# A change to a kernel

A Trainium2 kernel in raw Bass. Each change is traced through the code before it is run; then its result is given, and at the end why.

## The inputs

From the reference program:

~~~python
kernel_name = 'mk_lm_tower_d1_tok_ids768_r4_a3f2ce'
~~~

The reference program's inputs, by name, type and shape:

~~~text
x: int32 [8, 256]
L0_tok_emb: float32 [8000, 192]
L0_tok_Wq: float32 [64, 192]
L0_tok_bq: float32 [192]
L0_tok_Wk: float32 [64, 192]
L0_tok_bk: float32 [192]
L0_tok_Wv: float32 [64, 192]
L0_tok_bv: float32 [192]
L0_tok_Wf: float32 [192, 192]
L0_tok_bf: float32 [192]
L0_tok_g1: float32 [192]
L0_tok_b1: float32 [192]
L0_tok_g2: float32 [192]
L0_tok_b2: float32 [192]
L0_attn_Wq: float32 [192, 192]
L0_attn_Wk: float32 [192, 192]
L0_attn_Wv: float32 [192, 192]
L0_attn_Wo: float32 [192, 192]
L0_attn_proj: float32 [64, 16]
L0_ffn_ln1_g: float32 [192]
L0_ffn_ln1_b: float32 [192]
L0_ffn_qkv_w: float32 [192, 576]
L0_ffn_qkv_b: float32 [576]
L0_ffn_proj_w: float32 [192, 192]
L0_ffn_proj_b: float32 [192]
L0_ffn_ln2_g: float32 [192]
L0_ffn_ln2_b: float32 [192]
L0_ffn_gate_w: float32 [192, 8]
L0_ffn_w1: float32 [8, 192, 768]
L0_ffn_b1: float32 [8, 768]
L0_ffn_w2: float32 [8, 768, 192]
L0_ffn_b2: float32 [8, 192]
~~~

## The kernel

This version passes the check below. Parts that the changes do not touch are left out, as marked.

~~~python
from contextlib import ExitStack
import numpy as np
import concourse.bass as bass
from concourse import mybir
F32 = mybir.dt.float32
BF16 = mybir.dt.bfloat16
I32 = mybir.dt.int32
ALU = mybir.AluOpType
ACT = mybir.ActivationFunctionType
AX = mybir.AxisListType.X
B, S, D, V = 8, 256, 192, 8000
T = B * S
H, HD = 12, 16
G, J = 3, 4
DC = D // 3
C1 = D - 128
M = 64
E, HID = 8, 768
HT = HID // 128
NT = T // 128
QT_ = S // 128
CH = 512
NCH = T // CH
LAYERS = 2
LAYER_LINKS = 84
STEPS = B * G
BN_EPS, LN_EPS, RF_EPS = 1e-5, 1e-5, 1e-4
class Chain:
    def __init__(self, eng, sem):
        self.eng, self.sem, self.base, self.k = eng, sem, 0, 0
    def put(self, ins):
        ins.then_inc(self.sem, 1)
        self.k += 1
    def wait(self):
        self.eng.wait_ge(self.sem, self.base + self.k)
    def link(self, ins):
        self.put(ins)
        self.wait()
    def enter(self, i, per):
        saved = self.base, self.k
        self.base, self.k = i * per + self.base + self.k, 0
        return saved, per
    def leave(self, mark, turns):
        (base, k), per = mark
        assert self.k == per, (self.k, per)
        self.base, self.k = base, k + turns * per
def build(nc, a, out):
    with ExitStack() as ctx:
        def sb(name, shape, dt=F32):
            return ctx.enter_context(nc.sbuf_tensor(name, shape, dt))
        def sem(name):
            return ctx.enter_context(nc.semaphore(name))
        PS = ctx.enter_context(nc.psum_tensor("PS", [128, 8, CH], F32))
        ident = sb("ident", [128, 128])
        perm_o = sb("perm_o", [128, 64])
        perm_s = sb("perm_s", [128, 64])
        head_ones = sb("head_ones", [128, J])
        pos = sb("pos", [128, QT_, D])
        expert_no = sb("expert_no", [128, E])
        mean_w = sb("mean_w", [128, 128])
        ones12 = sb("ones12", [H, 128])
        tok_wq = sb("tok_wq", [128, G, J, 32])
# ... lines 63 to 109 left out
        oT0, oT1 = nT0, nT1
        in0 = sb("in0", [128, 2, S])
        in1 = sb("in1", [C1 + 1, 2, S])
        carved = [0]
        def carve(n, dt=F32):
            flat = w2_s[:].rearrange("p e t d -> p (e t d)")[:, carved[0]:carved[0] + n]
            carved[0] += n
            assert carved[0] <= E * HT * D
            return flat if dt == F32 else flat.bitcast(dt)
        QT = carve(2 * S).rearrange("p (k q) -> p k q", k=2)
        KT = carve(2 * S).rearrange("p (k q) -> p k q", k=2)
        QTb = carve(S, BF16).rearrange("p (k q) -> p k q", k=2)
        KTb = carve(S, BF16).rearrange("p (k q) -> p k q", k=2)
        VA = carve(G * QT_ * J * 32).rearrange("p (g t j d) -> p g t j d", g=G, t=QT_, j=J)
        rmax = carve(QT_ * J * 32).rearrange("p (t j d) -> p t j d", t=QT_, j=J)
        FW = QT_ * H * M
        early = w1_1_all[:].rearrange("p e n -> p (e n)")
        P = early[:, 0:8 * QT_ * S].rearrange("p (n j t q) -> p n j t q", n=4, j=2, t=QT_)
        KP, QP = (early[:, n * FW:(n + 1) * FW].rearrange("p (t h m) -> p t h m", t=QT_, h=H) for n in range(2))
        QPT = early[:, 2 * FW:3 * FW].rearrange("p (t q n) -> p t q n", t=QT_, n=128)
        QK = early[:, 3 * FW:4 * FW].rearrange("p (g k q) -> p g k q", g=G, k=2)
        OS = carve(2 * S).rearrange("p (k q) -> p k q", k=2)
        rsum = carve(S)
        on = carve(S)
        stats = sb("stats", [128, 2, NCH, 6])
        mv = sb("mv", [128, 2, 2])
        eps_t = sb("eps_t", [128, 1])
        bn_s = sb("bn_s", [128, 3, 2])
        HB = sb("HB", [128, 2, HT, CH])
        sq = HB[:, 1, 0:4].rearrange("p (k c) q -> p k c q", k=2)
        rstd = HB[:, 1, 4:6]
        SQ = carve(G * 2 * S).rearrange("p (g k q) -> p g k q", g=G, k=2)
        VB = carve(QT_ * H * (HD + 1)).rearrange("p (t h d) -> p t h d", t=QT_, h=H)
# ... lines 143 to 146 left out
        CTX = carve(H * (HD + 1)).rearrange("p (q h d) -> p q h d", q=H // 2, h=2)
# ... lines 148 to 152 left out
        lg = sb("lg", [128, NT, E])
        gt = sb("gt", [128, 6, NT, E])
        gs = sb("gs", [128, 6, NT])
        gT_b = sb("gT_b", [E, S])
        names = """const_in weights_in moe_in pad_done out_done
            idx_ready pool_set pool_turn dve_step emb_sum emb_ps emb_ev h_ready
            in_ready proj_ps qkv_ev cast_done smax_ps smax_red mT_ps aug_done st_ps p_ready av_ps os_ev dn_ps o_done
            bn_var bn_root bn1_done ffn_ps lnm_ps ln_cent ln_sq lnv_ps ln_root ln_norm ln_aff
            rf_v rf_vev rf_qk rf_qkev rf_diag rf_diagev rf_dd rf_fmax rf_stT rf_std rf_stb rf_sub rf_exp rf_eps rf_ctx rf_ctxev
            rf_qpT rf_qpTev rf_out rf_o rf_oT rf_oTev rf_y rf_done
            xp_ps x2_done res_done lg_ps lg_ev lgT_ps gate_arg gate_exp gates_done gT_ps gT_ev
            fin_in fin_ps fin_cp fin_ev up_ps hid_ready down_ps y_done""".split()
        s = {n: sem(n) for n in names}
        rows_in = [sem(f"rows_in{b}") for b in range(B)]
        ctx.enter_context(nc.allow_non_contiguous_dma(reason="small vectors laid onto partitions once"))
        block = ctx.enter_context(nc.Block())
        consts = [(ident, a["c_ident"]), (perm_o, a["c_perm_o"]), (perm_s, a["c_perm_s"]), (head_ones, a["c_head_ones"]),
                  (pos, a["c_pos"].rearrange("(t p) d -> p t d", p=128)), (expert_no, a["c_expert_no"]),
                  (tok_idx, a["x"].rearrange("b (t p) -> p (b t)", p=128))]
        pads = []
        def by_head(w):
            return w.rearrange("c (g j d) -> c g j d", g=G, j=J)
        heads = []
        for w, src, lo, n, r0 in ((tok_wq, a["L0_tok_Wq"], 0, DC, 0), (tok_wk, a["L0_tok_Wk"], 0, DC, DC),
                                  (rf_wq0, a["L0_attn_Wq"], 0, 128, 0), (rf_wq1, a["L0_attn_Wq"], 128, C1, 0),
                                  (rf_wk0, a["L0_attn_Wk"], 0, 128, 0), (rf_wk1, a["L0_attn_Wk"], 128, C1, 0)):
# ... lines 179 to 181 left out
        for w, part, lo, n in ((ff_wq0, 0, 0, 128), (ff_wq1, 0, 128, C1), (ff_wk0, 1, 0, 128), (ff_wk1, 1, 128, C1)):
            for g in range(G):
                heads.append((w[0:n, g, :, 0:HD], by_head(qkv_w[:, part * D:(part + 1) * D])[lo:lo + n, g]))
        def bias_cols(t, v):
            return [(t[32 * j:32 * j + HD, :], v.rearrange("(g j d) -> j d g", g=G, j=J)[j]) for j in range(J)]
# ... lines 187 to 190 left out
        def row(v):
            return v.rearrange("(a d) -> a d", a=1)
        def cols(t, k, v):
            return [(t[:, k, 0:1], v[0:128].rearrange("(p a) -> p a", a=1)),
                    (t[0:C1, k, 1:2], v[128:D].rearrange("(p a) -> p a", a=1))]
# ... lines 196 to 209 left out
        moe = [(w1_0[:], a["L0_ffn_w1"][:, 0:128, :].rearrange("e c n -> c e n")),
               (b1_s[:], a["L0_ffn_b1"].rearrange("e (t p) -> p e t", p=128)),
               (b2_s[:], a["L0_ffn_b2"])]
        late = [(w1_1, a["L0_ffn_w1"][:, 128:D, :].rearrange("e c n -> c e n"))]
        late += [(w2_s[:, e], a["L0_ffn_w2"][e].rearrange("(t p) d -> p t d", p=128)) for e in range(E)]
        zeroed = [tok_wq, tok_wk, rf_wq0, rf_wq1, rf_wk0, rf_wk1, ff_wq0, ff_wq1, ff_wk0, ff_wk1, rf_proj, tok_qb, ff_qb]
        MEMSETS = len(zeroed) + 11
        WEIGHTS_IN = 16 * (len(plain) + len(heads))
        @block.sync
        def _(sp):
            for dst, src in consts:
                sp.dma_start(dst[:], src).then_inc(s["const_in"], 16)
            sp.dma_start(tok_kb[:], a["c_kones"]).then_inc(s["pad_done"], 16)
            sp.dma_start(ff_kb[:], a["c_kones"]).then_inc(s["pad_done"], 16)
            for dst, src in plain:
                sp.dma_start(dst, src).then_inc(s["weights_in"], 16)
            sp.wait_ge(s["pad_done"], 32)
            sp.wait_ge(s["pool_set"], MEMSETS)
            for dst, src in heads:
                sp.dma_start(dst, src).then_inc(s["weights_in"], 16)
            for dst, src in moe:
                sp.dma_start(dst, src).then_inc(s["moe_in"], 16)
            sp.wait_ge(s["o_done"], (LAYERS + 1) * STEPS)
            for dst, src in late:
                sp.dma_start(dst, src).then_inc(s["moe_in"], 16)
            sp.wait_ge(s["y_done"], 4 + NCH * 4 * E)
            sp.dma_start(out.rearrange("b (t p) d -> p (b t) d", p=128), rows[:]).then_inc(s["out_done"], 16)
            sp.wait_ge(s["out_done"], 16)
        @block.gpsimd
        def _(pool):
            k = 0
            for t in zeroed:
                nc.gpsimd.memset(t[:], 0.0).then_inc(s["pool_set"], 1)
                k += 1
            for t, v in ((mean_w[:], 1.0 / D), (ones12[:], 1.0), (eps_t[:], BN_EPS), (VA, 1.0), (VB, 1.0), (rmax, 0.0),
                         (hT1[C1:, :], 1.0), (nT1[C1:, :], 1.0), (CTX, 0.0),
                         (bn_g[64:, :, 1:2], 0.0), (bn_b[64:, :, 1:2], 0.0)):
                pool.wait_ge(s["pool_set"], k)
                nc.gpsimd.memset(t, v).then_inc(s["pool_set"], 1)
                k += 1
            assert k == MEMSETS
            pool.wait_ge(s["idx_ready"], 1)
            for t in range(NT):
                pool.indirect_dma_start(rows[:, t, :], None, a["L0_tok_emb"],
                                        bass.IndirectOffsetOnAxis(ap=idx_a[:, t:t + 1], axis=0)).then_inc(rows_in[t // QT_], 16)
            def then(value, name):
                pool.wait_ge(s[name], value)
                pool.sem_inc(s["pool_turn"], 1)
            def copy_in(src0, src1, b, slot):
                cols = bass.ds(b * S, S)
                nc.gpsimd.tensor_copy(in0[:, slot, :], src0[:, cols]).then_inc(s["in_ready"], 1)
                nc.gpsimd.tensor_copy(in1[:, slot, :], src1[:, cols]).then_inc(s["in_ready"], 1)
            def attention(src0, src1, s0):
                def turn(c, i):
                    then(3 * s0 + 18 * i + (3 * c + 2), "qkv_ev")
                    nc.gpsimd.tensor_copy(QTb[:, c % 2, :], QT[:, c % 2, :]).then_inc(s["cast_done"], 1)
                    nc.gpsimd.tensor_copy(KTb[:, c % 2, :], KT[:, c % 2, :]).then_inc(s["cast_done"], 1)
                    if c % G == 0 and c // G + 1 < B:
                        copy_in(src0, src1, 2 * i + c // G + 1, (c // G + 1) % 2)
                copy_in(src0, src1, 0, 0)
                for c in range(3):
                    turn(c, 0)
                with pool.Fori(0, 3) as i:
                    for c in range(3, 9):
                        turn(c, i)
                for c in range(21, STEPS):
                    turn(c, 0)
            with pool.Fori(0, LAYERS) as l:
                then(l + 1, "h_ready")
                attention(hT0, hT1, l * STEPS)
            pool.wait_ge(s["ln_norm"], 2 * NCH)
            with pool.Fori(0, B) as b:
                then(b * 2 + 1, "rf_done")
                copy_in(nT0, nT1, b, 0)
            pool.wait_ge(s["ln_aff"], 2 * NCH)
            attention(nT0, nT1, LAYERS * STEPS)
            pool.wait_ge(s["res_done"], 2)
            pool.wait_ge(s["gT_ev"], 1)
            with pool.Fori(0, B) as b:
                then(b + 1, "fin_ps")
                cols = bass.ds(b * S, S)
                nc.gpsimd.tensor_copy(in0[:, 0, :], hT0[:, cols]).then_inc(s["fin_in"], 1)
                nc.gpsimd.tensor_copy(in1[0:C1, 0, :], hT1[0:C1, cols]).then_inc(s["fin_in"], 1)
                nc.gpsimd.tensor_copy(gT_b[:], gatesT[:, cols]).then_inc(s["fin_in"], 1)
        @block.tensor
        def _(pe):
            pe.sem_inc(s["fin_ps"], 1)
            pe.sem_inc(s["down_ps"], 8)
            pe.wait_ge(s["const_in"], 16 * len(consts))
            for b in range(B):
                pe.wait_ge(s["emb_sum"], b + 1)
                if b >= 4:
                    pe.wait_ge(s["emb_ev"], 2 * (b - 3))
                for t in range(QT_):
                    pe.transpose(PS[:, 2 * (b % 4), 128 * t:128 * t + 128], rows[:, QT_ * b + t, 0:128], ident[:])
                    last = pe.transpose(PS[0:C1, 2 * (b % 4) + 1, 128 * t:128 * t + 128], rows[:, QT_ * b + t, 128:D],
                                        ident[:])
                last.then_inc(s["emb_ps"], 1)
            def proj(c, step, wq, wk, wv, batch2):
                g, pb = c % G, (c // G) % 2
                if c % G == 0:
                    pe.wait_ge(s["in_ready"], batch2)
                if c > 0:
                    pe.wait_ge(s["qkv_ev"], 3 * step)
                ins = (in0[:, pb, :], in1[:, pb, :])
                for w, lo in ((wq, 0), (wk, S)):
                    for n, (wt, ch) in enumerate(w):
                        pe.matmul(PS[:, 6, lo:lo + S], wt[:, g].rearrange("c j d -> c (j d)"),
                                  ins[ch][0:wt.shape[0]], start=n == 0, stop=n == len(w) - 1)
                if c > 2:
                    pe.wait_ge(s["os_ev"], step - 2)
                for t in range(QT_):
                    for n, (wt, ch) in enumerate(wv):
                        last = pe.matmul(PS[:, 7, S + 64 * t:S + 64 * t + 64],
                                         ins[ch][0:wt.shape[0], 128 * t:128 * t + 128],
                                         wt[:, 64 * g:64 * g + 64], start=n == 0, stop=n == len(wv) - 1)
                last.then_inc(s["proj_ps"], 1)
            def smax(c, step):
                p = c % 2
                pe.wait_ge(s["cast_done"], 2 * (step + 1))
                for j in range(J):
                    if j == 0 and c > 0:
                        pe.wait_ge(s["aug_done"], step)
                    if j == 1 and c > 2:
                        pe.wait_ge(s["o_done"], step - 2)
                    if j >= 2:
                        pe.wait_ge(s["smax_red"], 4 * step + j - 1)
                    for t in range(QT_):
                        last = pe.matmul(PS[:, 4 + j % 2, S * t:S * t + S],
                                         QTb[32 * j:32 * j + 32, p, 128 * t:128 * t + 128],
                                         KTb[32 * j:32 * j + 32, p, :], start=True, stop=True)
                    last.then_inc(s["smax_ps"], 1)
            def turn_max(c, step):
                pe.wait_ge(s["smax_red"], 4 * (step + 1))
                for t in range(QT_):
                    last = pe.transpose(PS[:, 4, 128 * t:128 * t + 128], rmax[:, t].rearrange("p j d -> p (j d)"),
                                        ident[:])
                last.then_inc(s["mT_ps"], 1)
            def scores(c, step):
                p = c % 2
                pe.wait_ge(s["aug_done"], step + 1)
                for h in range(2):
                    if c > 0:
                        pe.wait_ge(s["p_ready"], 2 * step + h - 1)
                    for t in range(QT_):
                        for j in (2 * h, 2 * h + 1):
                            last = pe.matmul(PS[:, j, S * t:S * t + S],
                                             KT[32 * j:32 * j + 32, p, 128 * t:128 * t + 128],
                                             QT[32 * j:32 * j + 32, p, :], start=True, stop=True)
                    last.then_inc(s["st_ps"], 1)
            def weigh(c, step):
                if c > 0:
                    pe.wait_ge(s["os_ev"], step)
                pe.wait_ge(s["p_ready"], 2 * (step + 1))
                pe.wait_ge(s["qkv_ev"], 3 * step + 3 * (min(c + 2, STEPS - 1) - c + 1))
                for j in range(J):
                    for t in range(QT_):
                        last = pe.matmul(PS[32 * j:32 * j + 32, 7, 0:S], VA[:, c % G, t, j, :],
                                         P[:, 2 * (c % 2) + j // 2, j % 2, t, :], start=t == 0, stop=t == QT_ - 1,
                                         skip_group_check=True)
                last.then_inc(s["av_ps"], 1)
            def dense(c, step):
                lo = 64 * (c % G % 2)
                pe.wait_ge(s["os_ev"], step + 1)
                if c == STEPS - 1:
                    pe.wait_ge(s["o_done"], step)
                pe.matmul(PS[lo:lo + 64, 5, 0:S], perm_o[:], OS[:, c % 2, :], start=True, stop=True)
                pe.matmul(PS[lo:lo + 64, 5, S:2 * S], perm_s[:], OS[:, c % 2, :], start=True, stop=True)\
                  .then_inc(s["dn_ps"], 1)
            def attention(s0, b0, wq, wk, wv):
                def pj(c, i):
                    proj(c, s0 + 6 * i + c, wq, wk, wv, 2 * (b0 + 2 * i + c // G + 1))
                def turn(c, i):
                    step = s0 + 6 * i + c
                    scores(c, step)
                    if c + 1 < STEPS:
                        smax(c + 1, step + 1)
                    if c > 0:
                        weigh(c - 1, step - 1)
                    if c + 2 < STEPS:
                        pj(c + 2, i)
                    if c + 1 < STEPS:
                        turn_max(c + 1, step + 1)
                    if c > 0:
                        dense(c - 1, step - 1)
                pj(0, 0)
                pj(1, 0)
                smax(0, s0)
                turn_max(0, s0)
                for c in range(3):
                    turn(c, 0)
                with pe.Fori(0, 3) as i:
                    for c in range(3, 9):
                        turn(c, i)
                for c in range(21, STEPS):
                    turn(c, 0)
                weigh(STEPS - 1, s0 + STEPS - 1)
                dense(STEPS - 1, s0 + STEPS - 1)
            def linear(w0, w1, x0, x1, done):
                for c in range(NCH):
                    cs = slice(CH * c, CH * c + CH)
                    for k, (lo, n) in enumerate(((0, 128), (128, C1))):
                        pe.matmul(PS[0:n, 2 * c + k, :], w0[:, lo:lo + n], x0[:, cs], start=True, stop=False)
                        pe.matmul(PS[0:n, 2 * c + k, :], w1[:, lo:lo + n], x1[:, cs], start=False, stop=True)\
                          .then_inc(s[done], 1)
            def layer_norm(x0, x1, y0, y1, n, src_ready=None):
                if src_ready:
                    pe.wait_ge(s[src_ready[0]], src_ready[1])
                for c in range(NCH):
                    cs = slice(CH * c, CH * c + CH)
                    pe.matmul(PS[:, c, :], mean_w[:], x0[:, cs], start=True, stop=False)
                    pe.matmul(PS[:, c, :], mean_w[0:C1, :], x1[0:C1, cs], start=False, stop=True).then_inc(s["lnm_ps"], 1)
                for c in range(NCH):
                    pe.wait_ge(s["ln_sq"], 2 * (n * NCH + c + 1))
                    pe.matmul(PS[:, 4 + c, :], mean_w[:], sq[:, c % 2, 0, :], start=True, stop=False)
                    pe.matmul(PS[:, 4 + c, :], mean_w[0:C1, :], sq[0:C1, c % 2, 1, :], start=False, stop=True)\
                      .then_inc(s["lnv_ps"], 1)
            pe.wait_ge(s["weights_in"], WEIGHTS_IN)
            pe.wait_ge(s["pool_set"], MEMSETS)
            with pe.Fori(0, LAYERS) as l:
                attention(l * STEPS, l * B, [(tok_wq, 0)], [(tok_wk, 0)], [(tok_wv, 1)])
# ... lines 431 to 434 left out
            with pe.Fori(0, B) as b:
                pe.wait_ge(s["in_ready"], b * 2 + IN0 + 2)
                pe.wait_ge(s["rf_done"], b * 2 + 1)
                for t in range(QT_):
# ... lines 439 to 539 left out
            def up(c, cs, e):
                for m in range(HT):
                    k = HT * e + m
                    pe.wait_ge(s["hid_ready"], c * (E * HT) + (k + 1))
                    pe.matmul(PS[:, k % 4, :], w1_0[:, e, 128 * m:128 * m + 128], nT0[:, cs], start=True, stop=False)
                    pe.matmul(PS[:, k % 4, :], w1_1[:, e, 128 * m:128 * m + 128], nT1[0:C1, cs], start=False, stop=True)\
                      .then_inc(s["up_ps"], 1)
            def down(c, e):
                pe.wait_ge(s["hid_ready"], c * (E * HT) + (HT * (e + 1) + 4))
                for q in range(4):
                    pe.wait_ge(s["y_done"], c * (4 * E) + (4 * e + q + 1))
                    for m in range(HT):
                        last = pe.matmul(PS[:, 4 + q, 0:D], HB[:, e % 2, m, 128 * q:128 * q + 128], w2_s[:, e, m, :],
                                         start=m == 0, stop=m == HT - 1)
                    last.then_inc(s["down_ps"], 1)
# ... lines 555 to 563 left out
        def _(act):
            act.sem_inc(s["hid_ready"], 4)
            act.wait_ge(s["pool_set"], MEMSETS)
            for b in range(B):
                act.wait_ge(s["emb_ps"], b + 1)
                nc.scalar.copy(hT0[:, S * b:S * b + S], PS[:, 2 * (b % 4), 0:S]).then_inc(s["emb_ev"], 1)
                nc.scalar.copy(hT1[0:C1, S * b:S * b + S], PS[0:C1, 2 * (b % 4) + 1, 0:S]).then_inc(s["emb_ev"], 1)
            def exps(c, step, scale):
                for h in range(2):
                    act.wait_ge(s["st_ps"], 2 * step + (h + 1))
                    nc.scalar.activation(P[:, 2 * (c % 2) + h].rearrange("p j t q -> p (j t q)"),
                                         PS[:, 2 * h:2 * h + 2, :].rearrange("p b q -> p (b q)"), ACT.Exp,
                                         scale=scale).then_inc(s["p_ready"], 1)
            def read_out(c, step):
                act.wait_ge(s["av_ps"], step + 1)
                nc.scalar.copy(OS[:, c % 2, :], PS[:, 7, 0:S]).then_inc(s["os_ev"], 1)
            def qkv(c, step, func, qb, kb):
                g = c % G
                act.wait_ge(s["proj_ps"], step + 1)
                nc.scalar.activation(QT[:, c % 2, :], PS[:, 6, 0:S], func, bias=qb[:, g:g + 1]).then_inc(s["qkv_ev"], 1)
                nc.scalar.activation(KT[:, c % 2, :], PS[:, 6, S:2 * S], func, bias=kb[:, g:g + 1]).then_inc(s["qkv_ev"], 1)
                nc.scalar.activation(VA[:, g, :, :, 0:HD],
                                     PS[:, 7, S:S + 128].rearrange("p (t j d) -> p t j d", t=QT_, j=J), func)\
                  .then_inc(s["qkv_ev"], 1)
            def attention(s0, func, qb, kb, scale):
                def turn(c, i):
                    step = s0 + 6 * i + c
                    exps(c, step, scale)
                    if c > 0:
                        read_out(c - 1, step - 1)
                    if c + 2 < STEPS:
                        qkv(c + 2, step + 2, func, qb, kb)
                qkv(0, s0, func, qb, kb)
                qkv(1, s0 + 1, func, qb, kb)
                for c in range(3):
                    turn(c, 0)
                with act.Fori(0, 3) as i:
                    for c in range(3, 9):
                        turn(c, i)
                for c in range(21, STEPS):
                    turn(c, 0)
                read_out(STEPS - 1, s0 + STEPS - 1)
            def layer_norm(y0, y1, n, aff=None):
                for c in range(NCH):
                    cs = slice(CH * c, CH * c + CH)
                    act.wait_ge(s["ln_cent"], 2 * (n * NCH + c + 1))
                    if c >= 2:
                        act.wait_ge(s["lnv_ps"], n * NCH + c - 1)
                    nc.scalar.activation(sq[:, c % 2, 0, :], y0[:, cs], ACT.Square).then_inc(s["ln_sq"], 1)
                    nc.scalar.activation(sq[0:C1, c % 2, 1, :], y1[0:C1, cs], ACT.Square).then_inc(s["ln_sq"], 1)
                for c in range(NCH):
                    act.wait_ge(s["lnv_ps"], n * NCH + c + 1)
                    if c >= 2:
                        act.wait_ge(s["ln_norm"], 2 * (n * NCH + c - 1))
                    nc.scalar.activation(rstd[:, c % 2, :], PS[:, 4 + c, :], ACT.Sqrt, bias=eps_t[:, 0:1])\
                      .then_inc(s["ln_root"], 1)
                if aff is not None:
                    for c in range(NCH):
                        cs = slice(CH * c, CH * c + CH)
                        act.wait_ge(s["ln_norm"], 2 * (n * NCH + c + 1))
                        nc.scalar.activation(y0[:, cs], y0[:, cs], ACT.Identity, bias=ln_b[:, aff, 0:1],
                                             scale=ln_g[:, aff, 0:1]).then_inc(s["ln_aff"], 1)
                        nc.scalar.activation(y1[0:C1, cs], y1[0:C1, cs], ACT.Identity, bias=ln_b[0:C1, aff, 1:2],
                                             scale=ln_g[0:C1, aff, 1:2]).then_inc(s["ln_aff"], 1)
# ... lines 628 to 635 left out
            with act.Fori(0, B) as b:
# ... lines 637 to 639 left out
                for g, bank in enumerate((6, 3, 4)):
                    act.wait_ge(s["rf_qk"], b * 3 + (g + 1))
                    for dst, func in ((QK, ACT.Copy), (SQ, ACT.Square)):
                        nc.scalar.activation(dst[:, g].rearrange("p k q -> p (k q)"), PS[:, bank, :], func,
                                             scale=float(HD) ** -0.25).then_inc(s["rf_qkev"], 1)
                for k, X in enumerate((KP, QP)):
                    act.wait_ge(s["rf_sub"], b * 2 + (k + 1))
# ... lines 647 to 658 left out
                act.wait_ge(s["rf_oT"], b + 1)
                nc.scalar.copy(obT0[:], PS[:, 6, 0:S]).then_inc(s["rf_oTev"], 1)
                nc.scalar.copy(obT1[:], PS[0:C1, 6, S:2 * S]).then_inc(s["rf_oTev"], 1)
            layer_norm(xT0, xT1, 1)
            layer_norm(nT0, nT1, 2, 0)
            attention(LAYERS * STEPS, ACT.Identity, ff_qb, ff_kb, float(HD) ** -0.5)
            layer_norm(nT0, nT1, 3, 1)
            for c in range(NCH):
                act.wait_ge(s["lg_ps"], c + 1)
                nc.scalar.copy(lgT[:, CH * c:CH * c + CH], PS[0:E, c, :]).then_inc(s["lg_ev"], 1)
            act.wait_ge(s["gate_arg"], 1)
            nc.scalar.activation(gs[:, 2, :], gs[:, 2, :], ACT.Exp).then_inc(s["gate_exp"], 1)
            act.wait_ge(s["gT_ps"], 1)
            nc.scalar.copy(gatesT, PS[0:E, 0:4, :].rearrange("p b q -> p (b q)")).then_inc(s["gT_ev"], 1)
            with act.Fori(0, B) as b:
                act.wait_ge(s["fin_ps"], b + 2)
                nc.scalar.copy(rows[:, bass.ds(b * QT_, QT_), :], PS[:, 5:7, D:2 * D]).then_inc(s["fin_cp"], 1)
            with act.Fori(0, NCH) as c:
                for e in range(E):
# ... lines 678 to 685 left out
        def _(dve):
# ... lines 687 to 690 left out
            tt, ts_, stt = nc.vector.tensor_tensor, nc.vector.tensor_scalar, nc.vector.scalar_tensor_tensor
            dve.wait_ge(s["const_in"], 16 * len(consts))
            ch.link(ts_(idx_b[:], tok_idx[:], 0, V, ALU.is_lt, ALU.mult))
            ch.link(tt(idx_b[:], idx_b[:], tok_idx[:], ALU.add))
            ts_(idx_a[:], idx_b[:], 0, V - 1, ALU.max, ALU.min).then_inc(s["idx_ready"], 1)
            for b in range(B):
                dve.wait_ge(rows_in[b], 32)
# ... lines 698 to 704 left out
            def maxima(c, step):
                for j in range(J):
                    dve.wait_ge(s["smax_ps"], 4 * step + (j + 1))
                    nc.vector.tensor_reduce(rmax[:, :, j, HD], PS[:, 4 + j % 2, :].rearrange("p (t k) -> p t k", t=QT_),
                                            AX, ALU.max).then_inc(s["smax_red"], 1)
                dve.wait_ge(s["mT_ps"], step + 1)
                q = QT[:, c % 2, :]
                tt(q, q, PS[:, 4, 0:S], ALU.subtract).then_inc(s["aug_done"], 1)
            def normalise(c, step, b, add):
                g = c % G
                lo, cols = 64 * (g % 2), bass.ds(b * S, S)
                rs = slice(lo, lo + 64)
                dve.wait_ge(s["dn_ps"], step + 1)
                ch.link(nc.vector.reciprocal(rsum[rs, :], PS[rs, 5, S:2 * S]))
                if add:
                    dst = (hT0, hT1)[g // 2][rs, cols]
                    ch.link(tt(on[rs, :], PS[rs, 5, 0:S], rsum[rs, :], ALU.mult))
                    tt(dst, dst, on[rs, :], ALU.add).then_inc(s["o_done"], 1)
                else:
                    tt((oT0, oT1)[g // 2][rs, cols], PS[rs, 5, 0:S], rsum[rs, :], ALU.mult).then_inc(s["o_done"], 1)
            def attention(s0, add):
                def turn(c, i):
                    step = s0 + 6 * i + c
                    if c + 1 < STEPS:
                        maxima(c + 1, step + 1)
                    if c > 0:
                        normalise(c - 1, step - 1, 2 * i + (c - 1) // G, add)
                maxima(0, s0)
                for c in range(3):
                    turn(c, 0)
                per = 12 if add else 6
                with dve.Fori(0, 3) as i:
                    mark = ch.enter(i, per)
                    for c in range(3, 9):
                        turn(c, i)
                    ch.leave(mark, 3)
                for c in range(21, STEPS):
                    turn(c, 0)
                normalise(STEPS - 1, s0 + STEPS - 1, B - 1, add)
            def batch_norm(n, done, roots):
# ... lines 745 to 749 left out
                ch.put(nc.vector.memset(mv[C1:, 1, :], 0.0))
                nc.vector.bn_aggr(mv[:, 0, :], stats[:, 0].rearrange("p c k -> p (c k)")).then_inc(s["bn_var"], 1)
                nc.vector.bn_aggr(mv[0:C1, 1, :], stats[0:C1, 1].rearrange("p c k -> p (c k)")).then_inc(s["bn_var"], 1)
                scale, shift, part = bn_s[:, 0, :], bn_s[:, 1, :], bn_s[:, 2, :]
                dve.wait_ge(s["bn_root"], roots)
# ... lines 755 to 759 left out
                ts_(hT1[0:C1, :], hT1[0:C1, :], bn_s[0:C1, 0, 1:2], bn_s[0:C1, 1, 1:2], ALU.mult, ALU.add)\
                    .then_inc(s[done], 1)
            def add_linear(x0, x1, ps, at):
                for c in range(NCH):
                    cs = slice(CH * c, CH * c + CH)
                    dve.wait_ge(s[ps], at + (2 * c + 2))
                    for k, (x, n) in enumerate(((x0, 128), (x1, C1))):
                        yield tt(x[0:n, cs], x[0:n, cs], PS[0:n, 2 * c + k, :], ALU.add)
            def layer_norm(x0, x1, y0, y1, n):
                for c in range(NCH):
                    cs = slice(CH * c, CH * c + CH)
                    dve.wait_ge(s["lnm_ps"], n * NCH + c + 1)
                    tt(y0[:, cs], x0[:, cs], PS[:, c, :], ALU.subtract).then_inc(s["ln_cent"], 1)
                    tt(y1[0:C1, cs], x1[0:C1, cs], PS[0:C1, c, :], ALU.subtract).then_inc(s["ln_cent"], 1)
                for c in range(NCH):
                    cs = slice(CH * c, CH * c + CH)
                    dve.wait_ge(s["ln_root"], n * NCH + c + 1)
                    ch.link(nc.vector.reciprocal(rstd[:, c % 2, :], rstd[:, c % 2, :]))
                    tt(y0[:, cs], y0[:, cs], rstd[:, c % 2, :], ALU.mult).then_inc(s["ln_norm"], 1)
                    tt(y1[0:C1, cs], y1[0:C1, cs], rstd[0:C1, c % 2, :], ALU.mult).then_inc(s["ln_norm"], 1)
            dve.wait_ge(s["weights_in"], WEIGHTS_IN)
# ... lines 781 to 797 left out
                def wide(v):
                    return v[:, :, None].broadcast_to([128, QT_ * H, M])
# ... lines 800 to 835 left out
            for ins in add_linear(xT0, xT1, "xp_ps", 0):
                ins.then_inc(s["x2_done"], 1)
            dve.wait_ge(s["x2_done"], 2 * NCH)
            layer_norm(xT0, xT1, nT0, nT1, 3)
            tt(hT0[:], hT0[:], xT0[:], ALU.add).then_inc(s["res_done"], 1)
            tt(hT1[0:C1, :], hT1[0:C1, :], xT1[:], ALU.add).then_inc(s["res_done"], 1)
            def by_token(v):
                return v[:, :, None].broadcast_to([128, NT, E])
# ... lines 844 to 847 left out
            for n in range(2):
# ... lines 849 to 854 left out
                if n == 0:
                    ch.link(stt(gt[:, 2], pick, -3e38, lg[:], ALU.mult, ALU.add))
                    logits = gt[:, 2]
            tt(gs[:, 2, :], gs[:, 1, :], gs[:, 0, :], ALU.subtract).then_inc(s["gate_arg"], 1)
            dve.wait_ge(s["gate_exp"], 1)
            ch.link(ts_(gs[:, 4, :], gs[:, 2, :], 1.0, None, ALU.add))
# ... lines 861 to 873 left out
                        dve.wait_ge(s["down_ps"], c * (4 * E) + (4 * e + q + 9))
                        r = rows[:, bass.ds(c * 4 + q, 1), :]
                        stt(r, PS[:, 4 + q, 0:D], gt[:, 5, bass.ds(c * 4 + q, 1), e], r, ALU.mult, ALU.add)\
                            .then_inc(s["y_done"], 1)
def constants():
    c = {"c_ident": np.eye(128, dtype=np.float32)}
    po, ps = np.zeros((128, 64), np.float32), np.zeros((128, 64), np.float32)
    for j in range(J):
        for d in range(HD):
            po[32 * j + d, HD * j + d] = 1
            ps[32 * j + HD, HD * j + d] = 1
    c["c_perm_o"], c["c_perm_s"] = po, ps
    ho = np.zeros((128, J), np.float32)
    kones = np.zeros((128, G), np.float32)
    for j in range(J):
        ho[32 * j:32 * j + HD, j] = 0.5
        kones[32 * j + HD, :] = 1
    c["c_head_ones"], c["c_kones"] = ho, kones
    p, i = np.meshgrid(np.arange(S), np.arange(D // 2))
    pe = np.zeros((S, D), dtype=np.float32)
    pe[:, ::2] = np.sin(p / 2500 ** (2 * i / D)).T
    pe[:, 1::2] = np.cos(p / 2500 ** (2 * i / D)).T
    c["c_pos"] = pe
    c["c_expert_no"] = np.tile(np.arange(E, dtype=np.float32), (128, 1))
    return c
def kernel(**inputs):
# ... lines 900 to 906 left out
    for name, v in given.items():
# ... lines 908 to 910 left out
        aps[name] = nc.dram_tensor(f"in_{name}", v.shape, mybir.dt.from_np(v.dtype), kind="ExternalInput").ap()
    out = nc.dram_tensor("out_0", (B, S, D), F32, kind="ExternalOutput").ap()
# ... lines 913 to 916 left out
~~~

## The check

Each version is built for the chip and then run in the instruction-level simulator with its race detector on. The run must end, and the outputs must be finite and agree with the reference within bounds. A version can fail by a data race, a semaphore race, a deadlock, NaN or inf, wrong values, a read of memory that it has not written, or a refusal by the build. The simulator fills memory that was never written with NaN and refuses most reads of bytes that still belong to an earlier tile. The race detector takes semaphore waits and drains, with what follows from them, as order. Queue order serves between TensorE's matmuls and transposes, except in the row-tile case below; on another engine it does not order a compute instruction's write after an earlier compute instruction's read, whatever the distance. It also counts as data races, when nothing orders them, two engines on one PSUM bank and 32-partition quadrant, reads included; two matmuls from different row tiles of one tiling mode into one bank and quadrant; and two Pool instructions in which different Q7 cores both read or both write the same 16 partitions, the cores being counted from each operand's start partition. A wait on an engine's compute instruction covers its earlier compute instructions. Most reads of SBUF or PSUM bytes last written under another tensor's name are refused, padding included.

## Change 1, to the kernel above

~~~diff
--- before.py
+++ after.py
@@ -52,8 +52,8 @@
             return ctx.enter_context(nc.semaphore(name))
         PS = ctx.enter_context(nc.psum_tensor("PS", [128, 8, CH], F32))
         ident = sb("ident", [128, 128])
-        perm_o = sb("perm_o", [128, 64])
-        perm_s = sb("perm_s", [128, 64])
+        half_ones = sb("half_ones", [128, 2, 2, HD])
+        head_mask = sb("head_mask", [128, J])
         head_ones = sb("head_ones", [128, J])
         pos = sb("pos", [128, QT_, D])
         expert_no = sb("expert_no", [128, E])
@@ -119,7 +119,8 @@
         QT = carve(2 * S).rearrange("p (k q) -> p k q", k=2)
         KT = carve(2 * S).rearrange("p (k q) -> p k q", k=2)
         QTb = carve(S, BF16).rearrange("p (k q) -> p k q", k=2)
-        KTb = carve(S, BF16).rearrange("p (k q) -> p k q", k=2)
+        QM = carve(2 * J * S).rearrange("p (k j q) -> p k j q", k=2, j=J)
+        KMb = carve(J * S, BF16).rearrange("p (k j q) -> p k j q", k=2, j=J)
         VA = carve(G * QT_ * J * 32).rearrange("p (g t j d) -> p g t j d", g=G, t=QT_, j=J)
         rmax = carve(QT_ * J * 32).rearrange("p (t j d) -> p t j d", t=QT_, j=J)
         FW = QT_ * H * M
@@ -128,7 +129,6 @@
         KP, QP = (early[:, n * FW:(n + 1) * FW].rearrange("p (t h m) -> p t h m", t=QT_, h=H) for n in range(2))
         QPT = early[:, 2 * FW:3 * FW].rearrange("p (t q n) -> p t q n", t=QT_, n=128)
         QK = early[:, 3 * FW:4 * FW].rearrange("p (g k q) -> p g k q", g=G, k=2)
-        OS = carve(2 * S).rearrange("p (k q) -> p k q", k=2)
         rsum = carve(S)
         on = carve(S)
         stats = sb("stats", [128, 2, NCH, 6])
@@ -156,7 +156,7 @@
         gT_b = sb("gT_b", [E, S])
         names = """const_in weights_in moe_in pad_done out_done
             idx_ready pool_set pool_turn dve_step emb_sum emb_ps emb_ev h_ready
-            in_ready proj_ps qkv_ev cast_done smax_ps smax_red mT_ps aug_done st_ps p_ready av_ps os_ev dn_ps o_done
+            in_ready proj_ps v_ps qkv_ev cast_done smax_ps smax_red mT_ps aug_done st_ps p_ready av_ps o_done
             bn_var bn_root bn1_done ffn_ps lnm_ps ln_cent ln_sq lnv_ps ln_root ln_norm ln_aff
             rf_v rf_vev rf_qk rf_qkev rf_diag rf_diagev rf_dd rf_fmax rf_stT rf_std rf_stb rf_sub rf_exp rf_eps rf_ctx rf_ctxev
             rf_qpT rf_qpTev rf_out rf_o rf_oT rf_oTev rf_y rf_done
@@ -166,7 +166,7 @@
         rows_in = [sem(f"rows_in{b}") for b in range(B)]
         ctx.enter_context(nc.allow_non_contiguous_dma(reason="small vectors laid onto partitions once"))
         block = ctx.enter_context(nc.Block())
-        consts = [(ident, a["c_ident"]), (perm_o, a["c_perm_o"]), (perm_s, a["c_perm_s"]), (head_ones, a["c_head_ones"]),
+        consts = [(ident, a["c_ident"]), (head_mask, a["c_head_mask"]), (head_ones, a["c_head_ones"]),
                   (pos, a["c_pos"].rearrange("(t p) d -> p t d", p=128)), (expert_no, a["c_expert_no"]),
                   (tok_idx, a["x"].rearrange("b (t p) -> p (b t)", p=128))]
         pads = []
@@ -213,7 +213,7 @@
         late = [(w1_1, a["L0_ffn_w1"][:, 128:D, :].rearrange("e c n -> c e n"))]
         late += [(w2_s[:, e], a["L0_ffn_w2"][e].rearrange("(t p) d -> p t d", p=128)) for e in range(E)]
         zeroed = [tok_wq, tok_wk, rf_wq0, rf_wq1, rf_wk0, rf_wk1, ff_wq0, ff_wq1, ff_wk0, ff_wk1, rf_proj, tok_qb, ff_qb]
-        MEMSETS = len(zeroed) + 11
+        MEMSETS = len(zeroed) + 15
         WEIGHTS_IN = 16 * (len(plain) + len(heads))
         @block.sync
         def _(sp):
@@ -241,7 +241,8 @@
             for t in zeroed:
                 nc.gpsimd.memset(t[:], 0.0).then_inc(s["pool_set"], 1)
                 k += 1
-            for t, v in ((mean_w[:], 1.0 / D), (ones12[:], 1.0), (eps_t[:], BN_EPS), (VA, 1.0), (VB, 1.0), (rmax, 0.0),
+            for t, v in ((mean_w[:], 1.0 / D), (ones12[:], 1.0), (eps_t[:], BN_EPS), (VA, 0.0), (QM, 0.0), (VB, 1.0), (rmax, 0.0), (half_ones[:], 0.0),
+                         (half_ones[:, 0, 0], 1.0), (half_ones[:, 1, 1], 1.0),
                          (hT1[C1:, :], 1.0), (nT1[C1:, :], 1.0), (CTX, 0.0),
                          (bn_g[64:, :, 1:2], 0.0), (bn_b[64:, :, 1:2], 0.0)):
                 pool.wait_ge(s["pool_set"], k)
@@ -263,7 +264,9 @@
                 def turn(c, i):
                     then(3 * s0 + 18 * i + (3 * c + 2), "qkv_ev")
                     nc.gpsimd.tensor_copy(QTb[:, c % 2, :], QT[:, c % 2, :]).then_inc(s["cast_done"], 1)
-                    nc.gpsimd.tensor_copy(KTb[:, c % 2, :], KT[:, c % 2, :]).then_inc(s["cast_done"], 1)
+                    nc.gpsimd.tensor_tensor(KMb[:, c % 2], KT[:, c % 2, :][:, None, :].broadcast_to([128, J, S]),
+                                            head_mask[:, :, None].broadcast_to([128, J, S]), ALU.mult)\
+                      .then_inc(s["cast_done"], 1)
                     if c % G == 0 and c // G + 1 < B:
                         copy_in(src0, src1, 2 * i + c // G + 1, (c // G + 1) % 2)
                 copy_in(src0, src1, 0, 0)
@@ -305,7 +308,7 @@
                     last = pe.transpose(PS[0:C1, 2 * (b % 4) + 1, 128 * t:128 * t + 128], rows[:, QT_ * b + t, 128:D],
                                         ident[:])
                 last.then_inc(s["emb_ps"], 1)
-            def proj(c, step, wq, wk, wv, batch2):
+            def proj(c, step, wq, wk, batch2):
                 g, pb = c % G, (c // G) % 2
                 if c % G == 0:
                     pe.wait_ge(s["in_ready"], batch2)
@@ -314,30 +317,35 @@
                 ins = (in0[:, pb, :], in1[:, pb, :])
                 for w, lo in ((wq, 0), (wk, S)):
                     for n, (wt, ch) in enumerate(w):
-                        pe.matmul(PS[:, 6, lo:lo + S], wt[:, g].rearrange("c j d -> c (j d)"),
+                        last = pe.matmul(PS[:, 6, lo:lo + S], wt[:, g].rearrange("c j d -> c (j d)"),
                                   ins[ch][0:wt.shape[0]], start=n == 0, stop=n == len(w) - 1)
-                if c > 2:
-                    pe.wait_ge(s["os_ev"], step - 2)
+                last.then_inc(s["proj_ps"], 1)
+            def proj_v(c, step, wv):
+                g, pb = c % G, (c // G) % 2
+                ins = (in0[:, pb, :], in1[:, pb, :])
+                if c == 1:
+                    pe.wait_ge(s["qkv_ev"], 3 * step)
+                if c > 1:
+                    pe.wait_ge(s["smax_red"], 4 * step)
                 for t in range(QT_):
                     for n, (wt, ch) in enumerate(wv):
-                        last = pe.matmul(PS[:, 7, S + 64 * t:S + 64 * t + 64],
+                        last = pe.matmul(PS[:, 5, 64 * t:64 * t + 64],
                                          ins[ch][0:wt.shape[0], 128 * t:128 * t + 128],
                                          wt[:, 64 * g:64 * g + 64], start=n == 0, stop=n == len(wv) - 1)
-                last.then_inc(s["proj_ps"], 1)
+                last.then_inc(s["v_ps"], 1)
             def smax(c, step):
                 p = c % 2
                 pe.wait_ge(s["cast_done"], 2 * (step + 1))
                 for j in range(J):
                     if j == 0 and c > 0:
-                        pe.wait_ge(s["aug_done"], step)
-                    if j == 1 and c > 2:
-                        pe.wait_ge(s["o_done"], step - 2)
+                        pe.wait_ge(s["aug_done"], 4 * step)
+                    if j == 1:
+                        pe.wait_ge(s["qkv_ev"], 3 * step + (3 if c > 0 else 6))
                     if j >= 2:
                         pe.wait_ge(s["smax_red"], 4 * step + j - 1)
                     for t in range(QT_):
                         last = pe.matmul(PS[:, 4 + j % 2, S * t:S * t + S],
-                                         QTb[32 * j:32 * j + 32, p, 128 * t:128 * t + 128],
-                                         KTb[32 * j:32 * j + 32, p, :], start=True, stop=True)
+                                         QTb[:, p, 128 * t:128 * t + 128], KMb[:, p, j, :], start=True, stop=True)
                     last.then_inc(s["smax_ps"], 1)
             def turn_max(c, step):
                 pe.wait_ge(s["smax_red"], 4 * (step + 1))
@@ -347,38 +355,34 @@
                 last.then_inc(s["mT_ps"], 1)
             def scores(c, step):
                 p = c % 2
-                pe.wait_ge(s["aug_done"], step + 1)
                 for h in range(2):
                     if c > 0:
                         pe.wait_ge(s["p_ready"], 2 * step + h - 1)
                     for t in range(QT_):
                         for j in (2 * h, 2 * h + 1):
-                            last = pe.matmul(PS[:, j, S * t:S * t + S],
-                                             KT[32 * j:32 * j + 32, p, 128 * t:128 * t + 128],
-                                             QT[32 * j:32 * j + 32, p, :], start=True, stop=True)
+                            if t == 0:
+                                pe.wait_ge(s["aug_done"], 4 * step + (j + 1))
+                            last = pe.matmul(PS[:, j, S * t:S * t + S], KT[:, p, 128 * t:128 * t + 128],
+                                             QM[:, p, j, :], start=True, stop=True)
                     last.then_inc(s["st_ps"], 1)
             def weigh(c, step):
                 if c > 0:
-                    pe.wait_ge(s["os_ev"], step)
+                    pe.wait_ge(s["o_done"], step)
                 pe.wait_ge(s["p_ready"], 2 * (step + 1))
-                pe.wait_ge(s["qkv_ev"], 3 * step + 3 * (min(c + 2, STEPS - 1) - c + 1))
-                for j in range(J):
-                    for t in range(QT_):
-                        last = pe.matmul(PS[32 * j:32 * j + 32, 7, 0:S], VA[:, c % G, t, j, :],
-                                         P[:, 2 * (c % 2) + j // 2, j % 2, t, :], start=t == 0, stop=t == QT_ - 1,
-                                         skip_group_check=True)
+                pe.wait_ge(s["qkv_ev"], 3 * (step + 1))
+                for n in range(2 * QT_):
+                    hh, t = n // QT_, n % QT_
+                    for lo in (0, 64):
+                        for pr in range(2):
+                            j = 2 * pr + hh
+                            w = half_ones[:, hh].rearrange("p h d -> p (h d)") if lo else VA[:, c % G, t, j, :]
+                            last = pe.matmul(PS[lo + 32 * pr:lo + 32 * pr + 32, 7, 0:S], w,
+                                             P[:, 2 * (c % 2) + j // 2, j % 2, t, :], start=n == 0, stop=n == 2 * QT_ - 1,
+                                             skip_group_check=True)
                 last.then_inc(s["av_ps"], 1)
-            def dense(c, step):
-                lo = 64 * (c % G % 2)
-                pe.wait_ge(s["os_ev"], step + 1)
-                if c == STEPS - 1:
-                    pe.wait_ge(s["o_done"], step)
-                pe.matmul(PS[lo:lo + 64, 5, 0:S], perm_o[:], OS[:, c % 2, :], start=True, stop=True)
-                pe.matmul(PS[lo:lo + 64, 5, S:2 * S], perm_s[:], OS[:, c % 2, :], start=True, stop=True)\
-                  .then_inc(s["dn_ps"], 1)
             def attention(s0, b0, wq, wk, wv):
                 def pj(c, i):
-                    proj(c, s0 + 6 * i + c, wq, wk, wv, 2 * (b0 + 2 * i + c // G + 1))
+                    proj(c, s0 + 6 * i + c, wq, wk, 2 * (b0 + 2 * i + c // G + 1))
                 def turn(c, i):
                     step = s0 + 6 * i + c
                     scores(c, step)
@@ -390,10 +394,12 @@
                         pj(c + 2, i)
                     if c + 1 < STEPS:
                         turn_max(c + 1, step + 1)
-                    if c > 0:
-                        dense(c - 1, step - 1)
+                    if c + 2 < STEPS:
+                        proj_v(c + 2, step + 2, wv)
                 pj(0, 0)
+                proj_v(0, s0, wv)
                 pj(1, 0)
+                proj_v(1, s0 + 1, wv)
                 smax(0, s0)
                 turn_max(0, s0)
                 for c in range(3):
@@ -404,7 +410,6 @@
                 for c in range(21, STEPS):
                     turn(c, 0)
                 weigh(STEPS - 1, s0 + STEPS - 1)
-                dense(STEPS - 1, s0 + STEPS - 1)
             def linear(w0, w1, x0, x1, done):
                 for c in range(NCH):
                     cs = slice(CH * c, CH * c + CH)
@@ -574,23 +579,20 @@
                     nc.scalar.activation(P[:, 2 * (c % 2) + h].rearrange("p j t q -> p (j t q)"),
                                          PS[:, 2 * h:2 * h + 2, :].rearrange("p b q -> p (b q)"), ACT.Exp,
                                          scale=scale).then_inc(s["p_ready"], 1)
-            def read_out(c, step):
-                act.wait_ge(s["av_ps"], step + 1)
-                nc.scalar.copy(OS[:, c % 2, :], PS[:, 7, 0:S]).then_inc(s["os_ev"], 1)
             def qkv(c, step, func, qb, kb):
                 g = c % G
                 act.wait_ge(s["proj_ps"], step + 1)
                 nc.scalar.activation(QT[:, c % 2, :], PS[:, 6, 0:S], func, bias=qb[:, g:g + 1]).then_inc(s["qkv_ev"], 1)
                 nc.scalar.activation(KT[:, c % 2, :], PS[:, 6, S:2 * S], func, bias=kb[:, g:g + 1]).then_inc(s["qkv_ev"], 1)
-                nc.scalar.activation(VA[:, g, :, :, 0:HD],
-                                     PS[:, 7, S:S + 128].rearrange("p (t j d) -> p t j d", t=QT_, j=J), func)\
+                act.wait_ge(s["v_ps"], step + 1)
+                v = VA[:, g].rearrange("p t (q h) d -> p (t q) (h d)", h=2)
+                nc.scalar.activation(bass.AP(tensor=v.tensor, offset=v.offset, ap=[v.ap[0], v.ap[1], [48, 2], [1, HD]]),
+                                     PS[:, 5, 0:128].rearrange("p (t h d) -> p t h d", h=2, d=HD), func)\
                   .then_inc(s["qkv_ev"], 1)
             def attention(s0, func, qb, kb, scale):
                 def turn(c, i):
                     step = s0 + 6 * i + c
                     exps(c, step, scale)
-                    if c > 0:
-                        read_out(c - 1, step - 1)
                     if c + 2 < STEPS:
                         qkv(c + 2, step + 2, func, qb, kb)
                 qkv(0, s0, func, qb, kb)
@@ -602,7 +604,6 @@
                         turn(c, i)
                 for c in range(21, STEPS):
                     turn(c, 0)
-                read_out(STEPS - 1, s0 + STEPS - 1)
             def layer_norm(y0, y1, n, aff=None):
                 for c in range(NCH):
                     cs = slice(CH * c, CH * c + CH)
@@ -708,20 +709,21 @@
                     nc.vector.tensor_reduce(rmax[:, :, j, HD], PS[:, 4 + j % 2, :].rearrange("p (t k) -> p t k", t=QT_),
                                             AX, ALU.max).then_inc(s["smax_red"], 1)
                 dve.wait_ge(s["mT_ps"], step + 1)
-                q = QT[:, c % 2, :]
-                tt(q, q, PS[:, 4, 0:S], ALU.subtract).then_inc(s["aug_done"], 1)
+                for j in range(J):
+                    r = slice(32 * j, 32 * j + 32)
+                    tt(QM[r, c % 2, j, :], QT[r, c % 2, :], PS[r, 4, 0:S], ALU.subtract).then_inc(s["aug_done"], 1)
             def normalise(c, step, b, add):
                 g = c % G
                 lo, cols = 64 * (g % 2), bass.ds(b * S, S)
                 rs = slice(lo, lo + 64)
-                dve.wait_ge(s["dn_ps"], step + 1)
-                ch.link(nc.vector.reciprocal(rsum[rs, :], PS[rs, 5, S:2 * S]))
+                dve.wait_ge(s["av_ps"], step + 1)
+                ch.link(nc.vector.reciprocal(rsum[0:64, :], PS[64:128, 7, 0:S]))
                 if add:
                     dst = (hT0, hT1)[g // 2][rs, cols]
-                    ch.link(tt(on[rs, :], PS[rs, 5, 0:S], rsum[rs, :], ALU.mult))
+                    ch.link(tt(on[rs, :], PS[0:64, 7, 0:S], rsum[0:64, :], ALU.mult))
                     tt(dst, dst, on[rs, :], ALU.add).then_inc(s["o_done"], 1)
                 else:
-                    tt((oT0, oT1)[g // 2][rs, cols], PS[rs, 5, 0:S], rsum[rs, :], ALU.mult).then_inc(s["o_done"], 1)
+                    tt((oT0, oT1)[g // 2][rs, cols], PS[0:64, 7, 0:S], rsum[0:64, :], ALU.mult).then_inc(s["o_done"], 1)
             def attention(s0, add):
                 def turn(c, i):
                     step = s0 + 6 * i + c
@@ -877,12 +879,7 @@
                             .then_inc(s["y_done"], 1)
 def constants():
     c = {"c_ident": np.eye(128, dtype=np.float32)}
-    po, ps = np.zeros((128, 64), np.float32), np.zeros((128, 64), np.float32)
-    for j in range(J):
-        for d in range(HD):
-            po[32 * j + d, HD * j + d] = 1
-            ps[32 * j + HD, HD * j + d] = 1
-    c["c_perm_o"], c["c_perm_s"] = po, ps
+    c["c_head_mask"] = np.repeat(np.eye(J, dtype=np.float32), 32, axis=0)
     ho = np.zeros((128, J), np.float32)
     kones = np.zeros((128, G), np.float32)
     for j in range(J):
~~~

### Trace

1. The hunks in order.
- `perm_o`, `perm_s` go; `half_ones` [128,2,2,16] and `head_mask` [128,4] come.
- `KTb` becomes `KMb` (1024 words as bf16); `QM` (2048 words) is carved; `OS` goes.
- Semaphores: `v_ps` added, `os_ev` and `dn_ps` removed. `consts` now has `head_mask`.
- `MEMSETS` is +15; `VA` is set to 0, with memsets for `QM` and `half_ones`.
- Pool: the K cast becomes a masked multiply.
- PE: `proj` keeps Q and K (bank 6); `proj_v` writes bank 5 columns 0:128; `smax` and `scores` contract over 128 rows; `weigh` writes bank 7 in four quadrants; `dense` goes.
- ACT: `read_out` goes; V goes into a hand-built access pattern.
- DVE: four subtractions into `QM`; `normalise` reads bank 7.
- Constants: `c_head_mask`.

2. Memset count. The tuple list is mean_w, ones12, eps_t, VA, QM, VB, rmax, three half_ones, hT1, nT1, CTX, bn_g, bn_b: 15. `assert k == MEMSETS` holds. The overlapping half_ones memsets are split by `pool.wait_ge(s["pool_set"], k)`, and PE waits for all of them before attention.

3. Carved space. The limit is 8·6·192 = 9216 words. Visible: QT 512, KT 512, QTb 256, QM 2048, KMb 1024, VA 768, rmax 256, rsum 256, on 256, SQ 1536, VB 408, CTX 204: 8036. That leaves 1180 words for carves in the left-out lines around CTX, so the total cannot be formed. The visible part fits. Separate SBUF tensors shrink by 512 − 272 = 240 bytes per partition.

4. Who orders `head_mask` for Pool? DVE waits for the full `const_in` count before `idx_ready`, and Pool waits for `idx_ready`. Covered. The multiply has SBUF operands only, each [128,4,256], starting at partition 0; the mask is `np.repeat(np.eye(J), 32, axis=0)`. KMb is 2·4·256 bf16 elements, matching its carve.

KMb reuse: Pool turn c waits for K of step c, whose `proj_ps` follows smax(c−2) on PE, the last reader of that slot. Ordered.

5. Mathematics of the scores. KMb for j is zero outside rows 32j..32j+31, so 128-row contraction gives head j. QM starts zero everywhere and DVE writes only quadrant j of slice j, so stale rows never enter. Row 32j+16 of the transposed `rmax` holds the maximum; K has one in that row through `c_kones`, so the maximum is subtracted as before.

6. V access pattern. Merging t and the head pair gives step 64, count 4; then `[48, 2]`, `[1, HD]`. Even heads land at 0:16 of their 32, odd heads at 32+16 = 48, that is 16:32 of theirs. The last element is 63 in each 64, inside the block, and all later dims stay in the partition row. Input order t·pair, h, d is 4·2·16 = 128. The rest of VA remains 0.

7. `weigh`. n=0,1 take hh=0 with t=0,1; n=2,3 take hh=1. For pr=0, heads 0 and 1 accumulate in partitions 0..31: head 0 fills 0..15, head 1 fills 16..31. Pair 1 fills 32..63. The half_ones matmuls put each head's sum in the same places plus 64. Could four open groups in one bank clear each other? The Trainium skill's PSUM page says clearing and setting go by bank and quadrant, and groups in different quadrants are independent; the four outputs start at 0, 32, 64 and 96. Each first write has `start` at n==0. All use 128 rows, so no row tiles differ. Closed.

8. Bank 5 hand-over.
- Prologue: proj_v(0); proj(1) waits `qkv_ev` 3(s0+1), so ACT has read V(0); proj_v(1) waits the same. smax(0) j=1 waits 3·s0+6, so V(1) is read.
- Turn 0: smax(1) j=1 waits 3(s0+1)+3, already true. turn_max(1) and proj_v(2) wait `smax_red` 4(s0+2): maxima of step 1 finished with bank 5.
- Turn 1: smax(2) j=1 waits 3(s0+3): V(2) read.
- Middle, turn 10: proj_v(12) follows maxima(11); smax(12) waits V(12). Last: smax(31) waits 3(s0+32), produced by ACT turn 29.

Does the first proj_v(0) meet older users? It follows proj(0)'s `in_ready` wait, which rests on `h_ready`, whose increment is left out. In the third attention `ln_aff` covers ACT's square roots, which read bank 5.

9. Is there a cycle? ACT qkv(c+2) waits `v_ps` at the end of PE turn c. That end needs `smax_red` of step c+1, from DVE turn c's first part; smax(c+1) needs qkv(c+1), from ACT turn c−1. weigh(c−1) needs `o_done` of step c−2, from DVE turn c−1, whose `av_ps` came in PE turn c−1. Nothing points forward.

10. WAR on shared slots.
- QM slot: aug(c) waits `mT_ps` of step c, which follows scores(c−2). PE waits `aug_done` 4·step+j+1 before reading slice j.
- QT: qkv(c+2) overwrites the slot after proj(c+2), which follows scores(c), where all four increments of aug(c) were awaited. Pool's read was awaited through `cast_done`.
- Bank 4: smax j=0 waits `aug_done` 4·step, four per step. Right count.
- VA: weigh(c−1) precedes proj_v(c+2), and qkv(c+2) writes the same g.
- P: exps(c) waits scores(c), after weigh(c−2).
- in0/in1: Pool turn c overwrites the slot of batch c/3−1 after proj(c), and proj_v(c−1), its last reader, came one turn before proj(c).

11. `normalise`. Now `rsum[0:64]` is rewritten every step. Without queue order for write after read, is the earlier reader covered? With `add` the reader is linked. Without it, the reader increments `o_done`, weigh(next) waits `o_done` ≥ step, and DVE waits that weigh's `av_ps`. `on` closes by the same chain. Bank 7 is freed by that `o_done` wait.

Operand shapes: reciprocal takes 64 partitions starting at 64 and writes 64 starting at 0; the multiplies read both inputs at 0, one PSUM, one SBUF. The final add has both SBUF inputs in one quadrant. Links are still 2 or 1 per step: `per` 12 or 6.

12. Tail. The late weight load into w2_s waits `o_done` 96, reached after the last weigh and the last DVE reads; PE's waits bring in Pool and ACT. The removed `os_ev` and `dn_ps` have no visible use left.

13. Weighing. No visible fault. The riskiest new access is V sharing bank 5 with smax, closed by `pe.wait_ge(s["qkv_ev"], 3 * step + (3 if c > 0 else 6))` on one side and the `smax_red` wait in `proj_v` on the other. The remaining doubt is the carve total in left-out lines and the left-out waits after attention. The forecast is a pass.

Verdict before the run: it passes the check (chance of passing: 84 in 100).

### Result

The version passed the check.

## Why change 1 passed

A near version deadlocked:

~~~text
DeadlockException: Deadlock detected!
simulate(): machine quiescent with 13 timeline(s) still parked — deadlock:
  Core 0: PE waits for ACT, ACT waits for PE.
  The program has branches, so an instruction said to be still to come may never run.
  Core 0: PE is stuck at I-675 (Matmult, kernel.py:344): qkv_ev (Sem116) is 6 and must be >= 9. ACT I-3383 (Activation, kernel.py:582) adds 1 on each pass of its loop, and ACT is stuck in that loop at I-3407; 71 more instructions would add to it.
[cut]
~~~

From that version to this one:

~~~diff
--- before.py
+++ after.py
@@ -324,5 +324,8 @@
                 g, pb = c % G, (c // G) % 2
                 ins = (in0[:, pb, :], in1[:, pb, :])
-                pe.wait_ge(s["smax_red"], 4 * step - 4 * min(c, 1))
+                if c == 1:
+                    pe.wait_ge(s["qkv_ev"], 3 * step)
+                if c > 1:
+                    pe.wait_ge(s["smax_red"], 4 * step)
                 for t in range(QT_):
                     for n, (wt, ch) in enumerate(wv):
@@ -338,5 +341,5 @@
                         pe.wait_ge(s["aug_done"], 4 * step)
                     if j == 1:
-                        pe.wait_ge(s["qkv_ev"], 3 * step + 3 * min(STEPS - c, 2))
+                        pe.wait_ge(s["qkv_ev"], 3 * step + (3 if c > 0 else 6))
                     if j >= 2:
                         pe.wait_ge(s["smax_red"], 4 * step + j - 1)
~~~

The place most easily broken is PSUM bank 5, which `proj_v` and the odd heads of `smax` share. `smax(c)` must wait until ACT has read V(c), but it may not wait for a V that PE projects later. In a turn, after `scores(c, step)`, PE issues `smax(c + 1, step + 1)`, and later `pj(c + 2, i)` and `proj_v(c + 2, step + 2, wv)`.

The line `pe.wait_ge(s["qkv_ev"], 3 * step + (3 if c > 0 else 6))` keeps that. For c=1, step 1 it asks for 6, supplied by the prologue's two projections. The 6 at c=0 is right because both precede `smax(0, s0)`.

The near version asked `3 * step + 3 * min(STEPS - c, 2)`. At c=1, step 1 that is 9, which needs qkv(2); ACT can start that only after `proj_ps` reaches 3, and PE signals it behind the blocked matmul. The message matches: PE at I-675, "qkv_ev (Sem116) is 6 and must be >= 9", PE and ACT waiting for each other. ACT's I-3407 is likely the `proj_ps` wait in `qkv(2)`; the message does not name that semaphore.

The deciding rule comes from the code and the message: PE runs its matmuls in order, so a wait there cannot need work queued behind it on PE. The near version would likely hang a chip too; not run.

The trace in hindsight. The forecast was right. Step 9 decided it: it places `smax(c+1)` behind qkv(c+1) from ACT turn c−1 and finds that nothing points forward. Step 8 supplies the numbers, with "smax(1) j=1 waits 3(s0+1)+3, already true", which is 6 at s0=0, where the near version asked for 9.

Two steps carry false numbers, because `STEPS = B * G` is 8·3 = 24. In step 8 the last is smax(23), not smax(31); it waits 3(s0+24), produced by ACT turn 21. In step 12 the late load waits `o_done` 72, since `(LAYERS + 1) * STEPS` is 3·24, not 96. Neither changes the argument or the verdict. Recounted: 15 memsets and 8036 visible carved words of 9216 hold.

Step 3 could not total the carves, and steps 8 and 12 met left-out increments and uses. The pass settles for the checker that the carves fit, that no removed semaphore is still named, and that the hand-over into each attention is ordered.

To carry over. When a projection is split and its PSUM bank is shared with another stage, put numbers into each cross-engine wait for the prologue and first turn, and check that the increments it needs do not depend on instructions queued later on the waiting engine.
